# A change to a kernel

A Trainium2 kernel in raw Bass. Each change is traced through the code before it is run; then its result is given, and at the end why.

## The inputs

From the reference program:

~~~python
kernel_name = 'mk_flamingo_gated_d2_seqx_r4_d90d05'
~~~

The reference program's inputs, by name, type and shape:

~~~text
x: float32 [16, 256, 256]
ctx_1024: float32 [16, 256, 256]
g_xattn: float32 [2]
g_ffn: float32 [2]
L0_xattn_Wq_w: float32 [256, 256]
L0_xattn_Wq_b: float32 [256]
L0_xattn_Wk_w: float32 [256, 256]
L0_xattn_Wk_b: float32 [256]
L0_xattn_Wv_w: float32 [256, 256]
L0_xattn_Wv_b: float32 [256]
L0_xattn_Wo_w: float32 [256, 256]
L0_xattn_Wo_b: float32 [256]
L0_xattn_pos_emb: float32 [16, 64]
L0_ffn_gate_w: float32 [8, 256]
L0_ffn_gate_b: float32 [8]
L0_ffn_w1: float32 [8, 512, 256]
L0_ffn_b1: float32 [8, 512]
L0_ffn_w3: float32 [8, 512, 256]
L0_ffn_b3: float32 [8, 512]
L0_ffn_w2: float32 [8, 256, 256]
L0_ffn_b2: float32 [8, 256]
L0_ffn_sw1: float32 [512, 256]
L0_ffn_sb1: float32 [512]
L0_ffn_sw3: float32 [512, 256]
L0_ffn_sb3: float32 [512]
L0_ffn_sw2: float32 [256, 256]
L0_ffn_sb2: float32 [256]
L1_xattn_w_q: float32 [256, 256]
L1_xattn_b_q: float32 [256]
L1_xattn_w_kv: float32 [256, 512]
L1_xattn_b_kv: float32 [512]
L1_xattn_w_out: float32 [256, 256]
L1_xattn_b_out: float32 [256]
L1_ffn_Wq: float32 [256, 256]
L1_ffn_bq: float32 [256]
L1_ffn_Wk: float32 [256, 256]
L1_ffn_bk: float32 [256]
L1_ffn_Wv: float32 [256, 256]
L1_ffn_bv: float32 [256]
L1_ffn_Wp: float32 [256, 256]
L1_ffn_bp: float32 [256]
L1_ffn_Wr: float32 [15, 256]
L1_ffn_br: float32 [15]
L1_ffn_Ws: float32 [2, 256]
L1_ffn_bs: float32 [2]
L1_ffn_temperature: float32 [16, 1, 1]
L1_ffn_query_embedding: float32 [16, 1, 16]
~~~

## The kernel

This version passes the check below. Parts that the changes do not touch are left out, as marked.

~~~python
from contextlib import ExitStack
from itertools import chain
import concourse.bass as bass
from concourse import mybir
F32 = mybir.dt.float32
BF16 = mybir.dt.bfloat16
F16 = mybir.dt.float16
I16 = mybir.dt.int16
U32 = mybir.dt.uint32
ALU = mybir.AluOpType
ACT = mybir.ActivationFunctionType
AX = mybir.AxisListType
P = 128
D = 256
S = 256
B = 16
H = 16
HD = D // H
HB = 2 * HD
HG = P // HD
NC = D // P
NT = S // P
E = 8
NE = E + 1
F = 256
NPOS = 64
EPS = 1e-5
ALPHA = 1.702
LIMIT = 7.0
FLOOR = 2.0 ** -16 - 0.5
SCALE = 64.0
RESET = -1e9
INV_SQRT_HD = HD ** -0.5
MOVES = (32, 16, 8, 4, 2, 1)
TOP = 3
NG = H + 1
RING = 6
STACKS = tuple(a + b for a in ("k_", "q_") for b in ("first", "second", "stack_psum", "stack"))
ATT = ("qT_psum", "k_psum", "v_psum", "v_ready", "q_psum") + STACKS + (
             "scores", "max_ready", "maxT_psum", "maxT_ready", "scoresT", "pT_ready", "pv_done",
       "oH_ready", "heads_psum", "o_ready", "oT_psum", "oT_ready", "y_done")
LN = ("loads", "var_ready", "rstd_ready", "xn_ready", "xT_psum", "xT_ready")
GROUP_LOADS = ("first_loads", "second_loads", "third_loads")
SEMS = (["loads", *GROUP_LOADS, "stores", "transposed", "first", "evacuated", "consts", "step", "pool_step", "dve_core", "dve_side"]
        + ["core_" + n for n in LN + STACKS + (
            "ctxT_psum", "ctxT_ready", "k_psum", "v_psum", "v_ready", "q_psum", "q_ready",
            "offset_psum", "offset_ready", "scores", "scores_copied", "gates", "c", "shift", "shift_copied", "masks",
            "rises", "rest", "table", "moved", "slope", "steps", "partial", "z_ready", "exp", "pT_psum",
            "pT_ready", "pv_done", "o_ready")]
        + ["tail_" + n for n in ("ctxT_psum", "ctxT_ready", "heads_psum", "o_ready", "oT_psum", "oT_ready", "y_done")]
        + ["ffn_" + n for n in LN[1:] + (
            "x_first", "x_second", "logits", "max_ready", "exp", "cw_ready", "cwT_psum", "cwT_ready", "init", "h1_done",
            "h3_done", "h1_ready", "u_ready", "g_ready", "tanh", "a_ready", "y_done", "acc")]
        + ["cross_" + n for n in LN[1:] + ATT]
        + ["gated_" + n for n in LN[1:] + ATT + ("norm_ready", "rnorm_ready", "q_done", "logits", "glog", "gexp",
                                                 "x_ready")])
PHASES = [0.5] * (H + 1) + [1.4] * (H + 1)
PIECE_TIMES = [4] * (4 + 2 * NE) + [2] * 2 + [6] * 4 + PHASES + [5] * 3 + [3.5] * 7 + PHASES + [4] * 4
PER_BATCH = {
    "loads": 64, "stores": 32, "core_loads": 64, "core_var_ready": 1, "core_rstd_ready": 1, "core_xn_ready": 2,
    "core_xT_psum": 1, "core_xT_ready": 1, "core_k_first": 2, "core_k_second": 2, "core_k_stack_psum": 4,
    "core_k_stack": 4, "core_q_first": 2, "core_q_second": 2, "core_q_stack_psum": 4, "core_q_stack": 4,
    "core_ctxT_psum": 1, "core_ctxT_ready": 1, "core_k_psum": 1, "core_v_psum": 1, "core_v_ready": 1,
    "core_q_psum": 1, "core_q_ready": 2, "core_offset_psum": 1, "core_offset_ready": 1, "tail_ctxT_psum": 1,
    "tail_ctxT_ready": 1, "tail_heads_psum": 2, "tail_o_ready": 2, "tail_oT_psum": 1, "tail_oT_ready": 1,
    "tail_y_done": 1, "ffn_var_ready": 1, "ffn_rstd_ready": 1, "ffn_xn_ready": 2, "ffn_xT_psum": 1,
    "ffn_xT_ready": 1, "ffn_x_first": 2, "ffn_x_second": 2, "ffn_logits": 1, "ffn_max_ready": 1, "ffn_exp": 2,
    "ffn_cw_ready": 1, "ffn_cwT_psum": 1, "ffn_cwT_ready": 1, "ffn_init": 2, "ffn_h1_done": 18, "ffn_h3_done": 18,
    "ffn_h1_ready": 36, "ffn_u_ready": 36, "ffn_g_ready": 9, "ffn_tanh": 9, "ffn_a_ready": 9, "ffn_y_done": 9,
    "ffn_acc": 18, "cross_var_ready": 1, "cross_rstd_ready": 1, "cross_xn_ready": 2, "cross_xT_psum": 1,
    "cross_xT_ready": 1, "cross_k_psum": 1, "cross_v_psum": 1, "cross_v_ready": 1, "cross_q_psum": 1,
    "cross_k_first": 2, "cross_k_second": 2, "cross_k_stack_psum": 4, "cross_k_stack": 4, "cross_q_first": 2,
    "cross_q_second": 2, "cross_q_stack_psum": 4, "cross_q_stack": 4, "cross_scores": 16, "cross_max_ready": 9,
    "cross_maxT_psum": 1, "cross_maxT_ready": 1, "cross_scoresT": 16, "cross_pT_ready": 16, "cross_pv_done": 4,
    "cross_oH_ready": 4, "cross_heads_psum": 2, "cross_o_ready": 2, "cross_oT_psum": 1, "cross_oT_ready": 1,
    "cross_y_done": 1, "gated_var_ready": 1, "gated_rstd_ready": 1, "gated_xn_ready": 2, "gated_xT_psum": 1,
    "gated_xT_ready": 1, "gated_qT_psum": 1, "gated_k_psum": 1, "gated_v_psum": 1, "gated_v_ready": 1,
    "gated_q_psum": 1, "gated_k_first": 2, "gated_k_second": 2, "gated_k_stack_psum": 4, "gated_k_stack": 4,
    "gated_q_first": 2, "gated_q_second": 2, "gated_q_stack_psum": 4, "gated_q_stack": 4, "gated_scores": 16,
    "gated_max_ready": 9, "gated_maxT_psum": 1, "gated_maxT_ready": 1, "gated_scoresT": 16, "gated_pT_ready": 16,
    "gated_pv_done": 4, "gated_oH_ready": 4, "gated_heads_psum": 2, "gated_o_ready": 2, "gated_oT_psum": 1,
    "gated_oT_ready": 1, "gated_y_done": 1, "gated_norm_ready": 1, "gated_rnorm_ready": 1, "gated_q_done": 1,
    "gated_logits": 1, "gated_glog": 1, "gated_gexp": 1, "gated_x_ready": 1,
}
LAG = 3
PIECES = [0] * H
for at in range(len(PIECE_TIMES)):
    PIECES[int((sum(PIECE_TIMES[:at]) + PIECE_TIMES[at] / 2) * H / sum(PIECE_TIMES))] += 1
FIRST = [(2 * n + 1) // 3 for n in PIECES]
AHEAD = [1, 1, 0, 1, 1, 2] + [1] * (H - 6)
G = B * H
SLOTS = G + H + LAG
def side_pieces(s):
    return (PIECES[(s - LAG) % H], FIRST[(s - LAG) % H]) if s >= H + LAG else (0, 0)
def ahead_pieces(s):
    return AHEAD[s % H] if s >= 5 and s < G + 5 else 0
def raised_by(b):
    return {name: b * n for name, n in PER_BATCH.items()}
class Kernel:
    pass
class Norm:
    pass
class Attention:
    def __init__(self, wq, wk, wv, wo, bq, bk, bv, tbo):
        self.wq, self.wk, self.wv, self.wo = wq, wk, wv, wo
        self.bq, self.bk, self.bv, self.tbo = bq, bk, bv, tbo
def zero(nc, k):
    nc.gpsimd.sem_clear(range(k.sem[SEMS[0]].num, k.sem[SEMS[-1]].num + 1))
    nc.all_engine_barrier()
def stepper(eng, sem):
    count = [0]
    def step(ins, wait=True):
        count[0] += 1
        ins.then_inc(sem, 1)
        if wait:
            eng.wait_ge(sem, count[0])
        return count[0]
    return step
def transpose_weights(nc, k, groups, small_loads=()):
    sem = k.sem
    blocks, after = [], {}
    for g, group in enumerate(groups):
        after[len(blocks)] = g
        for _, destinations, view in group:
            blocks += [(dst, view) for dst in destinations]
    with nc.Block() as block:
        @block.sync
        def _(sp):
            n = 0
            for g, group in enumerate(groups):
                for src, destinations, _ in group:
                    rows = len(destinations)
                    sp.dma_start(k.stage[:, n:n + rows, :], src.rearrange("(r p) n -> p r n", p=P))\
                        .then_inc(sem[GROUP_LOADS[g]], 16)
                    n += rows
            for dst, src in small_loads:
                sp.dma_start(dst, src).then_inc(sem["loads"], 16)
            if small_loads:
                sp.wait_ge(sem["loads"], 16 * len(small_loads))
        @block.tensor
        def _(pe):
            for n in range(len(blocks)):
                if n in after:
                    pe.wait_ge(sem[GROUP_LOADS[after[n]]], 16 * len(groups[after[n]]))
                if n >= 8:
                    pe.wait_ge(sem["evacuated"], n - 7)
                for c in range(NC):
                    last = nc.tensor.transpose(k.bank[n % 8][:, c * P:(c + 1) * P],
                                               k.stage[:, n, c * P:(c + 1) * P], k.ident[:])
                last.then_inc(sem["transposed"], 1)
        def source(n):
            src = k.bank[n % 8][:, 0:D].rearrange("p (c r) -> p c r", c=NC)
            return src.rearrange("p c (j t) -> p c t j", t=2) if blocks[n][1] == "parity" else src
        @block.scalar
        def _(act):
            for n, (dst, view) in enumerate(blocks):
                if view == "parity":
                    act.wait_ge(sem["transposed"], n + 1)
                    nc.scalar.activation(dst[0], source(n), ACT.Copy, scale=SCALE).then_inc(sem["first"], 1)
        @block.vector
        def _(dve):
            firsts = 0
            for n, (dst, view) in enumerate(blocks):
                src = source(n)
                if view == "parity":
                    firsts += 1
                    dve.wait_ge(sem["first"], firsts)
                    for par in range(2):
                        last = nc.vector.scalar_tensor_tensor(dst[1][:, :, par, :], src[:, :, par, :], SCALE,
# ... lines 170 to 173 left out
                if view == "half":
                    nc.vector.tensor_scalar(dst, src, 0.5, None, ALU.mult).then_inc(sem["evacuated"], 1)
                else:
                    nc.vector.tensor_copy(dst, src).then_inc(sem["evacuated"], 1)
    zero(nc, k)
def norm_vector(nc, k, dve, step, n, p, at):
    sem = k.sem
    for t in range(NT):
        step(nc.vector.bn_stats(n.stats[:, t, :], n.x[:, t, :]))
        step(nc.vector.bn_aggr(n.mean_var[:, t, :], n.stats[:, t, :]))
    nc.vector.tensor_scalar(n.var[:], n.mean_var[:, :, 1], EPS, None, ALU.add).then_inc(sem[p + "var_ready"], 1)
    dve.wait_ge(sem[p + "rstd_ready"], at[p + "rstd_ready"] + 1)
    for t in range(NT):
        nc.vector.tensor_scalar(n.xn[:, t, :], n.x[:, t, :], n.mean_var[:, t, 0:1], n.rstd[:, t:t + 1],
                                ALU.subtract, ALU.mult).then_inc(sem[p + "xn_ready"], 1)
def norm_pool(nc, k, pool, n, p, at):
    pool.wait_ge(k.sem[p + "var_ready"], at[p + "var_ready"] + 1)
    nc.gpsimd.tensor_tensor(n.rstd[:], n.var[:], k.neghalf[:, 0:NT], ALU.pow)\
        .then_inc(k.sem[p + "rstd_ready"], 1)
def transpose_tokens(nc, k, bank, src):
    for c in range(NC):
        for t in range(NT):
            last = nc.tensor.transpose(bank[:, c * S + t * P:c * S + (t + 1) * P],
                                       src[:, t, c * P:(c + 1) * P], k.ident[:])
    return last
def whole(tile):
    return tile[:, :, :].rearrange("p a b -> p (a b)")
def feature_projection(nc, w, src, bank):
    for g in range(NC):
        for c in range(NC):
            last = nc.tensor.matmul(bank[:, g * S:(g + 1) * S], w[:, c, g * P:(g + 1) * P], src[:, c, :],
                                    start=(c == 0), stop=(c == NC - 1))
    return last
def token_projection(nc, w, src, bank):
    for t in range(NT):
        for c in range(NC):
            last = nc.tensor.matmul(bank[:, t * D:(t + 1) * D], src[:, c, t * P:(t + 1) * P], w[:, c, :],
                                    start=(c == 0), stop=(c == NC - 1))
    return last
def first_part(nc, bank, bias, parts, signal):
    for g in range(NC):
        src = bank[:, g * S:(g + 1) * S]
        if bias is None:
            ins = nc.scalar.activation(parts[:, 0, g, :], src, ACT.Copy)
        else:
            ins = nc.scalar.activation(parts[:, 0, g, :], src, ACT.Identity, bias=bias[:, g:g + 1])
        ins.then_inc(signal, 1)
def second_part(nc, bank, bias, parts, signal):
    for g in range(NC):
        src = bank[:, g * S:(g + 1) * S]
        nc.vector.scalar_tensor_tensor(parts[:, 1, g, :], src, 0.0 if bias is None else bias[:, g:g + 1],
                                       parts[:, 0, g, :], ALU.add, ALU.subtract).then_inc(signal, 1)
def stack_pair(nc, k, order, parts, m, bank):
    r = slice(HB * m, HB * (m + 1))
    for c in range(NC):
        for n in range(2):
            last = nc.tensor.matmul(bank[:, c * S:(c + 1) * S], k.select[r, order, n, :], parts[r, n, c, :],
                                    start=(n == 0), stop=(n == 1))
    return last
def copy_stacks(nc, act, m, bank, stack, done, signal, before):
    act.wait_ge(done, before + m + 1)
    nc.scalar.activation(stack[:, m::P // HB, :], bank[:].rearrange("p (c s) -> p c s", c=NC), ACT.Copy)\
        .then_inc(signal, 1)
def stack_of(h):
    pair = h % HG // 2
    return h // HG * (P // HB) + pair, slice(64 * (h % 2), 64 * (h % 2 + 1))
def scores(nc, h, queries, keys, bank):
    n, r = stack_of(h)
    for t in range(NT):
        last = nc.tensor.matmul(bank[:, t * S:(t + 1) * S], queries[r, n, t * P:(t + 1) * P], keys[r, n, :],
                                start=True, stop=True)
    return last
def out_rows(h):
    return slice(32 * (h % 4), 32 * (h % 4 + 1)), h // 4
def weigh_four(nc, v, width, pT, g, bank, group):
    for c in range(NT):
        for h in range(4 * g, 4 * g + 4):
            rows, _ = out_rows(h)
            last = nc.tensor.matmul(bank[rows, group * S:(group + 1) * S], v[:, c, h * width:h * width + 32],
                                    pT[h % len(pT)][:, c, :], start=(c == 0), stop=(c == NT - 1),
                                    tile_position=(0, 32 * (h % 4)))
    return last
def heads_to_tokens(nc, k, t, bank, src):
    for g in range(H // 4):
        last = nc.tensor.transpose(bank[:, g * P:(g + 1) * P], src[:, g, t * P:(t + 1) * P], k.ident[:])
    return last
def ahead_tensor(nc, k, pe, b):
    at = raised_by(b)
# ... lines 262 to 281 left out
    for t in range(NT):
        for g in range(NC):
            last = nc.tensor.matmul(bank[:, t * H + g * HG:t * H + (g + 1) * HG],
                                    k.core_qT[:, g, t * P:(t + 1) * P], k.first[:], start=True, stop=True)
    last.then_inc(sem["core_offset_psum"], 1)
    yield
# ... lines 288 to 300 left out
def core_tensor(nc, k, pe, side, ahead):
    sem = k.sem
    def raw(g):
        b, h = divmod(g, H)
        if g >= 1:
            pe.wait_ge(sem["core_scores_copied"], (NT + 1) * g)
        if h < HG and h % 2 == 0:
            pe.wait_ge(sem["core_k_stack"], P // HB * b + h // 2 + 1)
            pe.wait_ge(sem["core_q_stack"], P // HB * b + h // 2 + 1)
        scores(nc, h, k.core_queries, k.core_keys, k.bank[0]).then_inc(sem["core_scores"], 1)
    def table(g):
        if g >= 1:
            pe.wait_ge(sem["core_slope"], g)
        n, r = stack_of(g % H)
        for t in range(NT):
            last = nc.tensor.matmul(k.bank[1][:, t * S:(t + 1) * S], k.core_queries[r, n, t * P:(t + 1) * P],
                                    k.table[r, :], start=True, stop=True)
        last.then_inc(sem["core_table"], 1)
    def values(n):
        pe.wait_ge(sem["core_pT_ready"], 4 * n + 4)
        if n % (H // 4) == 0:
            pe.wait_ge(sem["core_v_ready"], n // (H // 4) + 1)
        weigh_four(nc, k.core_v, HD, k.core_pT, n % (H // 4), k.bank[3], 0).then_inc(sem["core_pv_done"], 1)
    raw(0)
    table(0)
    raw(1)
    for s in range(SLOTS):
        pieces, first = side_pieces(s)
        if 6 <= s < G + 3 and s % 4 == 2:
            values((s - 6) // 4)
        for _ in range(first):
            next(side)
        g = s - 2
        if 0 <= g < G:
            pe.wait_ge(sem["core_exp"], NT * (g + 1))
            if g >= 1:
                pe.wait_ge(sem["core_pT_ready"], g)
            if g >= 4 and g % 4 == 0:
                pe.wait_ge(sem["core_o_ready"], g // 4)
            transpose_tokens(nc, k, k.bank[3], k.core_prob).then_inc(sem["core_pT_psum"], 1)
        if s + 2 < G:
            raw(s + 2)
        for _ in range(pieces - first):
            next(side)
        if s + 1 < G:
            table(s + 1)
        for _ in range(ahead_pieces(s)):
            next(ahead, None)
def ahead_scalar(nc, k, act, b):
    at = raised_by(b)
    sem = k.sem
    bank = k.bank[2]
    act.wait_ge(sem["core_ctxT_psum"], at["core_ctxT_psum"] + 1)
    nc.scalar.activation(whole(k.core_ctxT), bank[:], ACT.Copy).then_inc(sem["core_ctxT_ready"], 1)
    yield
    yield
    act.wait_ge(sem["core_xT_psum"], at["core_xT_psum"] + 1)
    nc.scalar.activation(whole(k.core_norm.xT), bank[:], ACT.Copy).then_inc(sem["core_xT_ready"], 1)
    yield
    act.wait_ge(sem["core_k_psum"], at["core_k_psum"] + 1)
    first_part(nc, bank, k.bk_cope, k.core_k_parts, sem["core_k_first"])
    yield
    act.wait_ge(sem["core_q_psum"], at["core_q_psum"] + 1)
    for g in range(NC):
        nc.scalar.activation(k.core_qT[:, g, :], bank[:, g * S:(g + 1) * S], ACT.Identity,
                             bias=k.bq_cope[:, g:g + 1]).then_inc(sem["core_q_ready"], 1)
    first_part(nc, bank, k.bq_cope, k.core_q_parts, sem["core_q_first"])
    yield
    act.wait_ge(sem["core_offset_psum"], at["core_offset_psum"] + 1)
    nc.scalar.activation(k.core_offset[:, b % 2, :], bank[:, 0:NT * H], ACT.Copy)\
        .then_inc(sem["core_offset_ready"], 1)
    yield
    for m in range(P // HB):
        if b >= 1:
            act.wait_ge(sem["core_table"], H * (b - 1) + HG + 2 * m + 2)
        copy_stacks(nc, act, m, bank, k.core_keys, sem["core_k_stack_psum"], sem["core_k_stack"],
                    at["core_k_stack_psum"])
        yield
        copy_stacks(nc, act, m, bank, k.core_queries, sem["core_q_stack_psum"], sem["core_q_stack"],
                    at["core_q_stack_psum"])
        yield
    yield
    yield
def core_scalar(nc, k, act, side, ahead):
    sem = k.sem
    def gates(g):
        act.wait_ge(sem["core_scores"], g + 1)
        if g >= 1:
            act.wait_ge(sem["core_c"], g)
            act.wait_ge(sem["core_gates"], g)
        gate = k.gate[:, :, 0:S]
        nc.scalar.activation(gate, k.bank[0][:].rearrange("p (t s) -> p t s", t=NT), ACT.Tanh,
                             scale=-0.5 * INV_SQRT_HD).then_inc(sem["core_scores_copied"], 1)
        act.wait_ge(sem["core_scores_copied"], (NT + 1) * g + 1)
        nc.scalar.activation(gate, gate, ACT.Identity, scale=0.5, bias=k.half[:]).then_inc(sem["core_gates"], 1)
    def keep_scores(g):
        b, h = divmod(g, H)
        if g >= 3:
            act.wait_ge(sem["core_partial"], g - 2)
        for t in range(NT):
            nc.scalar.activation(k.core_scores[:, g % 3, t, :], k.bank[0][:, t * S:(t + 1) * S], ACT.Identity,
                                 bias=k.core_offset[:, b % 2, t * H + h:t * H + h + 1])\
                .then_inc(sem["core_scores_copied"], 1)
    def whole_part(g):
        act.wait_ge(sem["core_c"], g + 1)
        if g >= 1:
            act.wait_ge(sem["core_masks"], g)
            act.wait_ge(sem["core_rises"], g)
        nc.scalar.activation(k.shift[:, :, 0:S], k.c[:, :, 0:S], ACT.Identity, bias=k.floor[:])\
            .then_inc(sem["core_shift"], 1)
    gates(0)
    keep_scores(0)
    whole_part(0)
    for s in range(SLOTS):
        pieces, first = side_pieces(s)
        if s < G:
            act.wait_ge(sem["core_shift"], s + 1)
            if s >= 1:
                act.wait_ge(sem["core_rest"], s)
            nc.scalar.activation(k.shift16[:], k.shift[:, :, 0:S], ACT.Copy).then_inc(sem["core_shift_copied"], 1)
        if s + 1 < G:
            gates(s + 1)
            keep_scores(s + 1)
        g = s - 2
        if 0 <= g < G:
            b, h = divmod(g, H)
            act.wait_ge(sem["core_z_ready"], NT * (g + 1))
            if g >= 1:
                act.wait_ge(sem["core_pT_psum"], g)
            for t in range(NT):
                nc.scalar.activation(k.core_prob[:, t, :], k.steps[:, g % 2, t, :], ACT.Exp,
                                     bias=k.negmax[:, g % 2, t:t + 1], scale=-1.0,
                                     accum_out=k.core_sums[:, b % 2, t, h:h + 1]).then_inc(sem["core_exp"], 1)
        if 6 <= s < G + 3 and s % 4 == 2:
            n = (s - 6) // 4
            act.wait_ge(sem["core_pv_done"], n + 1)
            if n >= H // 4:
                act.wait_ge(sem["tail_heads_psum"], NT * (n // (H // 4)))
            nc.scalar.activation(k.core_oH[:, n % (H // 4), :], k.bank[3][:, 0:S], ACT.Copy)\
                .then_inc(sem["core_o_ready"], 1)
        for _ in range(first):
            next(side)
        if 0 <= g < G:
            act.wait_ge(sem["core_pT_psum"], g + 1)
            if g >= 4:
                act.wait_ge(sem["core_pv_done"], g // 4)
            nc.scalar.activation(whole(k.core_pT[g % 4]), k.bank[3][:], ACT.Copy)\
                .then_inc(sem["core_pT_ready"], 1)
        for _ in range(pieces - first):
            next(side)
        if s < G:
            act.wait_ge(sem["core_moved"], s + 1)
            if s >= 1:
                act.wait_ge(sem["core_steps"], 2 * s)
            nc.scalar.activation(whole(k.slope), k.bank[1][:], ACT.Copy).then_inc(sem["core_slope"], 1)
        if s + 1 < G:
            whole_part(s + 1)
        for _ in range(ahead_pieces(s)):
            next(ahead, None)
def ahead_pool(nc, k, pool, b):
    yield
    norm_pool(nc, k, pool, k.core_norm, "core_", raised_by(b))
    for _ in range(15):
        yield
def core_pool(nc, k, pool, side, ahead):
    sem = k.sem
    for s in range(SLOTS):
        g = s - 1
        if 0 <= g < G:
            if s < G:
# ... lines 471 to 482 left out
            pool.wait_ge(sem["core_shift_copied"], s + 1)
            if s >= 1:
                pool.wait_ge(sem["core_steps"], 2 * s)
            nc.gpsimd.tensor_tensor(k.neg_rest[:], k.shift16[:], k.c[:, :, 0:S], ALU.subtract)\
                .then_inc(sem["core_rest"], 1)
        if 0 <= g < G:
            pool.wait_ge(sem["core_steps"], 2 * g + 2)
            nc.gpsimd.tensor_tensor(k.partial[:], k.partial[:], k.core_scores[:, g % 3], ALU.add)\
                .then_inc(sem["core_partial"], 1)
            pool.wait_ge(sem["core_partial"], g + 1)
        if s < G:
            pool.wait_ge(sem["core_rest"], s + 1)
        for _ in range(side_pieces(s)[0]):
            next(side)
        for _ in range(ahead_pieces(s)):
            next(ahead, None)
def ahead_vector(nc, k, dve, step, b):
    at = raised_by(b)
    sem = k.sem
    yield
    dve.wait_ge(sem["core_loads"], at["core_loads"] + 16 * 2 * NT)
    norm_vector(nc, k, dve, step, k.core_norm, "core_", at)
    yield
    yield
    dve.wait_ge(sem["core_k_first"], at["core_k_first"] + NC)
# ... lines 508 to 512 left out
    for _ in range(10):
# ... lines 514 to 518 left out
def core_vector(nc, k, dve, step, side, ahead):
    sem = k.sem
    flat = "p t s -> p (t s)"
    def scan(g):
        dve.wait_ge(sem["core_gates"], g + 1)
        if g >= 1:
            dve.wait_ge(sem["core_rest"], g)
            dve.wait_ge(sem["core_shift_copied"], g)
            dve.wait_ge(sem["core_rises"], g)
        nc.vector.tensor_tensor_scan(
            k.c[:].rearrange(flat)[:, ::-1], k.gate[:].rearrange(flat)[:, ::-1],
            k.cap[:].rearrange(flat)[:, ::-1], 0.0, ALU.add, ALU.max).then_inc(sem["core_c"], 1)
    def rises(g):
        dve.wait_ge(sem["core_shift"], g + 1)
        if g >= 2:
            dve.wait_ge(sem["core_steps"], 2 * (g - 2) + 1)
        nc.vector.tensor_tensor(k.rises[:, g % 2], k.shift[:, :, 1:S + 1], k.shift[:, :, 0:S], ALU.is_equal)\
            .then_inc(sem["core_rises"], 1)
    def head_sums(b):
        dve.wait_ge(sem["core_exp"], NT * H * (b + 1))
        step(nc.vector.reciprocal(k.core_rsum[:], k.core_sums[:, b % 2]))
    tab = k.bank[1][:].rearrange("p (t s) -> p t s", t=NT)
    scan(0)
    for s in range(SLOTS):
        pieces, _ = side_pieces(s)
        if s >= H + LAG and s % H == LAG:
            head_sums(s // H - 1)
        if s < G:
            dve.wait_ge(sem["core_shift"], s + 1)
            for n, b in enumerate(MOVES):
                last = nc.vector.tensor_scalar(k.masks[:, n], k.shift[:, :, 0:S], b, None, ALU.bitwise_and)
            last.then_inc(sem["core_masks"], 1)
            rises(s)
            for n, b in enumerate(MOVES):
                if n == 0:
                    dve.wait_ge(sem["core_table"], s + 1)
                    dve.wait_ge(sem["core_masks"], s + 1)
                else:
                    dve.wait_ge(sem["dve_core"], moved)
                move = nc.vector.copy_predicated(tab[:, :, 0:S - b], k.masks[:, n, :, 0:S - b], tab[:, :, b:S])
                if b > 1:
                    moved = step(move, wait=False)
                else:
                    move.then_inc(sem["core_moved"], 1)
        if s + 1 < G:
            scan(s + 1)
        for _ in range(pieces):
            next(side)
        g = s - 1
        if 0 <= g < G:
            dve.wait_ge(sem["core_steps"], 2 * g + 1)
            z = k.steps[:, g % 2]
            summed = step(nc.vector.tensor_tensor_scan(z.rearrange(flat)[:, ::-1], k.keep[:].rearrange(flat)[:, ::-1],
                                                       z.rearrange(flat)[:, ::-1], 0.0, ALU.mult, ALU.add),
                          wait=False)
            dve.wait_ge(sem["core_partial"], g + 1)
            dve.wait_ge(sem["dve_core"], summed)
            for t in range(NT):
                nc.vector.tensor_tensor_reduce(
                    out=z[:, t, :], in0=z[:, t, :], in1=k.partial[:, t, :], scale=-INV_SQRT_HD,
                    scalar=3e38, op0=ALU.add, op1=ALU.min, accum_out=k.negmax[:, g % 2, t:t + 1])\
                    .then_inc(sem["core_z_ready"], 1)
            dve.wait_ge(sem["core_z_ready"], NT * (g + 1))
        for _ in range(ahead_pieces(s)):
            next(ahead, None)
def side_tensor(nc, k, pe, b):
    at = raised_by(b)
    sem = k.sem
    n = k.norm
    pe.wait_ge(sem["core_o_ready"], (b + 1) * H // 4)
    if b >= 1:
        pe.wait_ge(sem["gated_glog"], b)
    for t in range(NT):
        heads_to_tokens(nc, k, t, k.bank[4 + t], k.core_oH).then_inc(sem["tail_heads_psum"], 1)
    yield
    pe.wait_ge(sem["tail_o_ready"], at["tail_o_ready"] + NT)
# ... lines 595 to 613 left out
    def up(m):
        e, par = divmod(m, 2)
        if m == 0:
            pe.wait_ge(sem["ffn_x_second"], at["ffn_x_second"] + NC)
        for w, bank, signal in ((k.w1, 4, "ffn_h1_done"), (k.w3, 5 + m % 2, "ffn_h3_done")):
            if bank == 4 and m >= 1:
                pe.wait_ge(sem["ffn_h1_ready"], at["ffn_h1_ready"] + 2 * m)
            if bank != 4 and m >= 2:
                pe.wait_ge(sem["ffn_u_ready"], at["ffn_u_ready"] + 2 * (m - 1))
            for f in range(2):
                for n, (c, a, b) in enumerate(products):
                    last = nc.tensor.matmul(k.bank[bank][:, f * S:(f + 1) * S],
                                            w[:, e, a, c, par, f * P:(f + 1) * P], k.x_parts[:, b, c, :],
                                            start=(n == 0), stop=(n == len(products) - 1))
            last.then_inc(sem[signal], 1)
    def down(e):
        pe.wait_ge(sem["ffn_a_ready"], at["ffn_a_ready"] + e + 1)
        if e == 0:
            pe.wait_ge(sem["ffn_init"], at["ffn_init"] + 2)
        else:
            pe.wait_ge(sem["ffn_acc"], at["ffn_acc"] + 2 * e)
        for t in range(NT):
            for f in range(2):
                last = nc.tensor.matmul(k.bank[7][:, t * D:(t + 1) * D], k.a[:, e % 2, f, t * P:(t + 1) * P],
                                        k.w2[:, e, f, :], start=(f == 0), stop=(f == 1))
        last.then_inc(sem["ffn_y_done"], 1)
# ... lines 640 to 644 left out
    for t in range(NT):
        last = nc.tensor.transpose(k.bank[7][0:NE, t * P:(t + 1) * P], k.cw[:, t, :], k.ident[:])
    last.then_inc(sem["ffn_cwT_psum"], 1)
    yield
    up(2)
    pe.wait_ge(sem["ffn_cwT_ready"], at["ffn_cwT_ready"] + 1)
    for t in range(NT):
        last = nc.tensor.matmul(k.bank[7][:, t * D:(t + 1) * D], k.cwT[0:NE, t * P:(t + 1) * P],
                                k.b2[0:NE, :], start=True, stop=True)
    last.then_inc(sem["ffn_init"], 1)
    yield
    up(3)
    down(0)
    yield
    for e in range(2, NE):
        up(2 * e)
        yield
        up(2 * e + 1)
        down(e - 1)
        yield
    down(NE - 1)
    yield
    yield
    yield from attention_tensor(nc, k, pe, "cross", at)
    yield from attention_tensor(nc, k, pe, "gated", at)
def side_scalar(nc, k, act, b):
    at = raised_by(b)
# ... lines 672 to 684 left out
    def first_linear(m):
        e, par = divmod(m, 2)
        act.wait_ge(sem["ffn_h1_done"], at["ffn_h1_done"] + m + 1)
        if m >= 2:
            act.wait_ge(sem["ffn_u_ready"], at["ffn_u_ready"] + 2 * (m - 1))
        for f in range(2):
            nc.scalar.activation(k.h1[:, m % 2, f, :], k.bank[4][:, f * S:(f + 1) * S], ACT.Identity,
                                 bias=k.b1[:, par, f, e:e + 1], scale=SCALE ** -2)\
                .then_inc(sem["ffn_h1_ready"], 1)
# ... lines 694 to 699 left out
    yield
    for e in range(NE):
        if e >= 1:
            first_linear(2 * e)
            if e == 1:
                act.wait_ge(sem["ffn_cwT_psum"], at["ffn_cwT_psum"] + 1)
                nc.scalar.activation(k.cwT[0:NE, :], k.bank[7][0:NE, 0:S], ACT.Copy)\
                    .then_inc(sem["ffn_cwT_ready"], 1)
            yield
# ... lines 709 to 716 left out
def side_pool(nc, k, pool, b):
    at = raised_by(b)
    yield
    yield
    norm_pool(nc, k, pool, k.norm, "ffn_", at)
    for _ in range(2 + 2 * NE + 2):
        yield
    for kind in ("cross", "gated"):
# ... lines 725 to 727 left out
        if kind == "gated":
            yield
            pool.wait_ge(k.sem[p + "norm_ready"], at[p + "norm_ready"] + 1)
            nc.gpsimd.tensor_tensor(k.rnorm[:], k.sumsq[:], k.neghalf[:], ALU.pow)\
                .then_inc(k.sem[p + "rnorm_ready"], 1)
        for _ in range((5 if kind == "gated" else 3) + 2 * H + (6 if kind == "gated" else 5)):
            yield
def side_vector(nc, k, dve, step, b):
    at = raised_by(b)
# ... lines 737 to 757 left out
    def hidden(m):
        e, par = divmod(m, 2)
        dve.wait_ge(sem["ffn_h3_done"], at["ffn_h3_done"] + m + 1)
        for f in range(2):
            dve.wait_ge(sem["ffn_h1_ready"], at["ffn_h1_ready"] + 2 * m + f + 1)
            nc.vector.scalar_tensor_tensor(k.u[:, par, f, :], k.bank[5 + m % 2][:, f * S:(f + 1) * S],
                                           k.b3[:, par, f, e:e + 1], k.h1[:, m % 2, f, :],
                                           ALU.add, ALU.mult).then_inc(sem["ffn_u_ready"], 1)
        dve.wait_ge(sem["ffn_u_ready"], at["ffn_u_ready"] + 2 * m + 2)
    both = "p f s -> p (f s)"
    def gate_part(e):
        hidden(2 * e)
        if e >= 1:
            dve.wait_ge(sem["ffn_a_ready"], at["ffn_a_ready"] + e)
        nc.vector.tensor_scalar(k.eg, k.u[:, 0].rearrange(both), LIMIT, None, ALU.min)\
            .then_inc(sem["ffn_g_ready"], 1)
    def linear_part(e):
        hidden(2 * e + 1)
        step(nc.vector.tensor_scalar(k.el, k.u[:, 1].rearrange(both), -LIMIT, LIMIT, ALU.max, ALU.min), wait=False)
        dve.wait_ge(sem["ffn_tanh"], at["ffn_tanh"] + e + 1)
        step(nc.vector.scalar_tensor_tensor(k.eg, k.eth, 1.0, k.eg, ALU.add, ALU.mult))
        if e >= 2:
            dve.wait_ge(sem["ffn_y_done"], at["ffn_y_done"] + e - 1)
        nc.vector.scalar_tensor_tensor(k.a[:, e % 2].rearrange(both), k.el, 1.0, k.eg,
                                       ALU.add, ALU.mult).then_inc(sem["ffn_a_ready"], 1)
    def accumulate(e):
        dve.wait_ge(sem["ffn_y_done"], at["ffn_y_done"] + e + 1)
        for t in range(NT):
            nc.vector.scalar_tensor_tensor(k.acc[:, t, :], k.bank[7][:, t * D:(t + 1) * D],
                                           k.cw[:, t, e:e + 1], k.acc[:, t, :], ALU.mult, ALU.add)\
                .then_inc(sem["ffn_acc"], 1)
        dve.wait_ge(sem["ffn_acc"], at["ffn_acc"] + 2 * e + 2)
# ... lines 790 to 817 left out
    yield
    for e in range(2, NE):
        gate_part(e)
        yield
# ... lines 822 to 824 left out
    yield
    accumulate(NE - 1)
    step(nc.vector.scalar_tensor_tensor(whole(k.norm.x), whole(k.acc), k.tanh_g[:, 2:3], whole(k.norm.x),
                                        ALU.mult, ALU.add))
# ... lines 829 to 831 left out
def add_to_x(nc, k, step, bank, scale, bias_row):
    x = k.norm.x
    step(nc.vector.scalar_tensor_tensor(whole(x), bank[:], scale, whole(x), ALU.mult, ALU.add))
    step(nc.vector.tensor_tensor(x[:], x[:], bias_row[:].unsqueeze(1).broadcast_to([P, NT, D]), ALU.add))
def attention_tensor(nc, k, pe, kind, at):
# ... lines 837 to 840 left out
    def keys_and_values(src):
        feature_projection(nc, w.wk, src, k.bank[5]).then_inc(sem[p + "k_psum"], 1)
        token_projection(nc, w.wv, src, k.bank[6]).then_inc(sem[p + "v_psum"], 1)
    def key_stacks():
        pe.wait_ge(sem[p + "k_second"], at[p + "k_second"] + NC)
        pe.wait_ge(sem[p + "v_ready"], at[p + "v_ready"] + 1)
        for m in range(P // HB):
            if m >= 2:
                pe.wait_ge(sem[p + "k_stack"], at[p + "k_stack"] + m - 1)
            stack_pair(nc, k, 1, k.k_parts, m, k.bank[5 + m % 2]).then_inc(sem[p + "k_stack_psum"], 1)
# ... lines 851 to 856 left out
    if kind == "gated":
        token_projection(nc, w.wq, n.xT, k.bank[7]).then_inc(sem[p + "q_psum"], 1)
        keys_and_values(n.xT)
    else:
        feature_projection(nc, w.wq, n.xT, k.bank[7]).then_inc(sem[p + "q_psum"], 1)
    yield
    if kind == "gated":
# ... lines 864 to 868 left out
        transpose_tokens(nc, k, k.bank[4], k.qn).then_inc(sem[p + "qT_psum"], 1)
    else:
        key_stacks()
    yield
# ... lines 873 to 892 left out
    def weigh_values(g):
        pe.wait_ge(sem[p + "pT_ready"], at[p + "pT_ready"] + 4 * g + 4)
        if g >= 2:
            pe.wait_ge(sem[p + "oH_ready"], at[p + "oH_ready"] + g - 1)
        weigh_four(nc, k.v, HD + 1, k.pT, g, k.bank[4], g % 2).then_inc(sem[p + "pv_done"], 1)
    pe.wait_ge(sem[p + "maxT_ready"], at[p + "maxT_ready"] + 1)
    for h in range(H):
# ... lines 900 to 907 left out
        last.then_inc(sem[p + "scoresT"], 1)
        if h >= 4 and h % 4 == 0:
            weigh_values(h // 4 - 1)
        yield
# ... lines 912 to 931 left out
def attention_scalar(nc, k, act, kind, at):
# ... lines 933 to 935 left out
    def keys():
        act.wait_ge(sem[p + "k_psum"], at[p + "k_psum"] + 1)
        first_part(nc, k.bank[5], w.bk, k.k_parts, sem[p + "k_first"])
    def key_stacks():
        for m in range(P // HB):
            copy_stacks(nc, act, m, k.bank[5 + m % 2], k.keys, sem[p + "k_stack_psum"], sem[p + "k_stack"],
                        at[p + "k_stack_psum"])
# ... lines 943 to 947 left out
    if kind == "gated":
        keys()
    else:
        act.wait_ge(sem[p + "q_psum"], at[p + "q_psum"] + 1)
        first_part(nc, k.bank[7], w.bq, k.q_parts, sem[p + "q_first"])
# ... lines 953 to 973 left out
    def values(g):
        act.wait_ge(sem[p + "pv_done"], at[p + "pv_done"] + g + 1)
        nc.scalar.activation(k.oH[:, g, :], k.bank[4][:, g % 2 * S:(g % 2 + 1) * S], ACT.Copy)\
            .then_inc(sem[p + "oH_ready"], 1)
# ... lines 978 to 1120 left out
            def core_loads(b):
                if b >= 1:
                    sp.wait_ge(sem["core_offset_psum"], b)
                    sp.wait_ge(sem["core_q_stack_psum"], P // HB * b)
                for t in range(NT):
                    sp.dma_start(k.core_ctx[:, t, :], k.ctx_rows(b, t)).then_inc(sem["core_loads"], 16)
                    sp.dma_start(k.core_norm.x[:, t, :], k.x_rows(b, t)).then_inc(sem["core_loads"], 16)
            def store(b):
                sp.wait_ge(sem["gated_x_ready"], b + 1)
                for t in range(NT):
                    sp.dma_start(k.out_rows(b, t), k.norm.x[:, t, :]).then_inc(sem["stores"], 16)
                sp.wait_ge(sem["stores"], 16 * NT * (b + 1))
# ... lines 1133 to 1147 left out
        def _(pool):
            side = chain.from_iterable(side_pool(nc, k, pool, b) for b in range(B))
            ahead = chain.from_iterable(ahead_pool(nc, k, pool, b) for b in range(B))
            for _ in range(sum(AHEAD)):
                next(ahead)
            core_pool(nc, k, pool, side, ahead)
        @block.tensor
        def _(pe):
            side = chain.from_iterable(side_tensor(nc, k, pe, b) for b in range(B))
            ahead = chain.from_iterable(ahead_tensor(nc, k, pe, b) for b in range(B))
            for _ in range(sum(AHEAD)):
                next(ahead)
            core_tensor(nc, k, pe, side, ahead)
        @block.scalar
        def _(act):
            side = chain.from_iterable(side_scalar(nc, k, act, b) for b in range(B))
            ahead = chain.from_iterable(ahead_scalar(nc, k, act, b) for b in range(B))
            for _ in range(sum(AHEAD)):
                next(ahead)
            core_scalar(nc, k, act, side, ahead)
        @block.vector
        def _(dve):
            side_step = stepper(dve, sem["dve_side"])
            core_step = stepper(dve, sem["dve_core"])
            side = chain.from_iterable(side_vector(nc, k, dve, side_step, b) for b in range(B))
            ahead = chain.from_iterable(ahead_vector(nc, k, dve, core_step, b) for b in range(B))
            for _ in range(sum(AHEAD)):
                next(ahead)
            core_vector(nc, k, dve, core_step, side, ahead)
    zero(nc, k)
def build(nc, x, ctx_in, g_xattn, g_ffn, Wq0, bq0, Wk0, bk0, Wv0, bv0, Wo0, bo0, pos_emb,
# ... lines 1179 to 1181 left out
    with ExitStack() as ctx:
        k = Kernel()
        k.stack = ctx
        def sb(name, shape, dt=F32):
            return k.stack.enter_context(nc.sbuf_tensor(name, shape, dt))
        k.sem = {name: ctx.enter_context(nc.semaphore(name)) for name in SEMS}
        k.banks = ctx.enter_context(nc.psum_tensor("banks", [P, 8, 512], F32))
# ... lines 1189 to 1210 left out
        k.first = sb("first", [P, HG])
# ... lines 1212 to 1313 left out
        def expert_group(a1, a3, a2, at):
            half = P // 2
            group = []
            for dst, src in ((k.w1, a1), (k.w3, a3)):
                group.append((src, [[dst[:, at, part, :, :, r * half:(r + 1) * half]
                                     .rearrange("p e c t j -> p (e c) t j") for part in range(2)]
                                    for r in range(2 * F // P)], "parity"))
            group.append((a2, [k.w2[:, at, :, r * P:(r + 1) * P].rearrange("p e f n -> p (e f) n")
                               for r in range(D // P)], "half"))
            return group
# ... lines 1324 to 1362 left out
            def _(act):
                step = stepper(act, sem["dve_side"])
                step(nc.scalar.activation(k.tanh_g[:], k.g_raw[:], ACT.Tanh))
                act.wait_ge(sem["consts"], 1)
                step(nc.scalar.activation(k.temp_tmp[:, 1, :], k.temp_tmp[:, 0, :], ACT.Exp, scale=-1.0))
                step(nc.scalar.activation(k.temp_tmp[:, 2, :], k.temp_tmp[:, 1, :], ACT.Ln, bias=1.0))
            @block.tensor
            def _(pe):
                for n, w in enumerate((k.wo_cope, k.wo_cross)):
                    for c in range(NC):
                        last = nc.tensor.matmul(k.bank[n][:, 0:D], k.bv_raw[:, n, c:c + 1].broadcast_to([P, P]),
                                                w[:, c, :], start=(c == 0), stop=(c == NC - 1))
                last.then_inc(sem["transposed"], 1)
# ... lines 1376 to 1402 left out
            def _(pe):
                for n in range(2):
                    for par in range(2):
                        for f in range(2):
                            at = (2 * n + par) * 2 + f
                            src = k.bias_rows[:, n, :].rearrange("e (f j t) -> e t f j", f=2, t=2)[:, par, f, :]
                            nc.tensor.transpose(k.bank[0][:, at * 16:at * 16 + NE], src, k.ident[0:NE, 0:NE])
                for c in range(NC):
                    last = nc.tensor.transpose(k.bank[2][:, c * 32:(c + 1) * 32],
                                               k.small_rows[:, c * P:(c + 1) * P], k.ident[0:32, 0:32])
                last.then_inc(sem["transposed"], 1)
            @block.vector
            def _(dve):
                dve.wait_ge(sem["transposed"], 1)
                src = k.bank[0][:, 0:128].rearrange("p (m e) -> p m e", e=16)
                for n, (dst, scale) in enumerate(((k.b1, 1.0 / SCALE), (k.b3, SCALE))):
                    nc.vector.tensor_scalar(dst[:].rearrange("p t f e -> p (t f) e"),
                                            src[:, 4 * n:4 * n + 4, 0:NE], scale, None, ALU.mult)
                src = k.bank[2][:, 0:64].rearrange("p (c n) -> p c n", c=NC)
                nc.vector.tensor_copy(k.wgate[:], src[:, :, 0:E])
                nc.vector.tensor_copy(k.wrs[:], src[:, :, E:E + NG])
# ... lines 1424 to 1448 left out
        def norm(name, x, xn, xT):
            n = Norm()
            n.x, n.xn, n.xT = x, xn, xT
            n.stats = sb(name + "stats", [P, NT, 6])
            n.mean_var = sb(name + "mean_var", [P, NT, 2])
            n.var = sb(name + "var", [P, NT])
            n.rstd = sb(name + "rstd", [P, NT])
            return n
# ... lines 1457 to 1505 left out
            def _(dve):
                nc.vector.memset(k.gate[:, :, S:S + 1], RESET)
                nc.vector.memset(k.shift[:, :, S:S + 1], 0)
                nc.vector.memset(v_heads[:, :, :, HD:HD + 1], 1.0)
                nc.vector.memset(k.v[:, :, H * (HD + 1):], 0.0)
                nc.vector.memset(k.core_v[:, :, D:], 0.0)
                nc.vector.memset(k.cw[:, :, E:NE], 1.0)
        zero(nc, k)
        all_batches(nc, k)
_INS = ['x', 'ctx_1024', 'g_xattn', 'g_ffn', 'L0_xattn_Wq_w', 'L0_xattn_Wq_b', 'L0_xattn_Wk_w', 'L0_xattn_Wk_b',
# ... lines 1516 to 1521 left out
def kernel(**inputs):
# ... lines 1523 to 1528 left out
    for name in _INS:
        a = _np.ascontiguousarray(inputs[name])
        arrays[f"in_{name}"] = a
        args.append(nc.dram_tensor(f"in_{name}", a.shape, _mybir.dt.from_np(a.dtype), kind="ExternalInput").ap())
    out = nc.dram_tensor("out_0", (B, S, D), F32, kind="ExternalOutput").ap()
# ... lines 1534 to 1536 left out
~~~

## The check

Each version is built for the chip and then run in the instruction-level simulator with its race detector on. The run must end, and the outputs must be finite and agree with the reference within bounds. A version can fail by a data race, a semaphore race, a deadlock, NaN or inf, wrong values, a read of memory that it has not written, or a refusal by the build. The simulator fills memory that was never written with NaN and refuses most reads of bytes that still belong to an earlier tile.

## Change 1, to the kernel above

~~~diff
--- before.py
+++ after.py
@@ -54,8 +54,6 @@
         + ["cross_" + n for n in LN[1:] + ATT]
         + ["gated_" + n for n in LN[1:] + ATT + ("norm_ready", "rnorm_ready", "q_done", "logits", "glog", "gexp",
                                                  "x_ready")])
-PHASES = [0.5] * (H + 1) + [1.4] * (H + 1)
-PIECE_TIMES = [4] * (4 + 2 * NE) + [2] * 2 + [6] * 4 + PHASES + [5] * 3 + [3.5] * 7 + PHASES + [4] * 4
 PER_BATCH = {
     "loads": 64, "stores": 32, "core_loads": 64, "core_var_ready": 1, "core_rstd_ready": 1, "core_xn_ready": 2,
     "core_xT_psum": 1, "core_xT_ready": 1, "core_k_first": 2, "core_k_second": 2, "core_k_stack_psum": 4,
@@ -82,18 +80,24 @@
     "gated_oT_ready": 1, "gated_y_done": 1, "gated_norm_ready": 1, "gated_rnorm_ready": 1, "gated_q_done": 1,
     "gated_logits": 1, "gated_glog": 1, "gated_gexp": 1, "gated_x_ready": 1,
 }
-LAG = 3
-PIECES = [0] * H
-for at in range(len(PIECE_TIMES)):
-    PIECES[int((sum(PIECE_TIMES[:at]) + PIECE_TIMES[at] / 2) * H / sum(PIECE_TIMES))] += 1
-FIRST = [(2 * n + 1) // 3 for n in PIECES]
-AHEAD = [1, 1, 0, 1, 1, 2] + [1] * (H - 6)
+LAG = 4
+MAXIMA = ("0" + 4 * "2" + 4 * "3" + 4 * "4" + 4 * "6" + "6", 5 * "F" + 12 * "M" + "L")
+PLAN = [("136", "FMM"), ("245", "FFM"), ("135", "FFM"), ("135", "FFM"), ("135", "FFM"), ("1245", "FFFM"),
+        ("1245", "FFML"), ("1346", "FFML"), MAXIMA, (12 * "5", 5 * "F" + 7 * "L"), ("00000346", "FFFFFMMM"),
+        ("346", "FMM"), ("046", "FMM"), MAXIMA, (14 * "5", 6 * "F" + 8 * "L"), ("000346", "FFFMML"), ("1", "F")]
+AHEAD = [1, 1, 1, 1, 1, 1, 0, 0, 2, 1, 1, 1, 2, 1, 1, 1]
 G = B * H
-SLOTS = G + H + LAG
+SLOTS = G + H + LAG + 1
+def side_plan(s):
+    b, q = divmod(s - H - LAG, H)
+    rest = PLAN[H] if q == 0 and 1 <= b <= B else ("", "")
+    new = PLAN[q] if 0 <= b < B else ("", "")
+    return rest[0] + new[0], rest[1] + new[1]
 def side_pieces(s):
-    return (PIECES[(s - LAG) % H], FIRST[(s - LAG) % H]) if s >= H + LAG else (0, 0)
+    groups = side_plan(s)[1]
+    return groups.count("F"), groups.count("M"), groups.count("L")
 def ahead_pieces(s):
-    return AHEAD[s % H] if s >= 5 and s < G + 5 else 0
+    return AHEAD[s % H] if s >= 8 else 0
 def raised_by(b):
     return {name: b * n for name, n in PER_BATCH.items()}
 class Kernel:
@@ -325,7 +329,7 @@
     table(0)
     raw(1)
     for s in range(SLOTS):
-        pieces, first = side_pieces(s)
+        first, middle, final = side_pieces(s)
         if 6 <= s < G + 3 and s % 4 == 2:
             values((s - 6) // 4)
         for _ in range(first):
@@ -340,10 +344,12 @@
             transpose_tokens(nc, k, k.bank[3], k.core_prob).then_inc(sem["core_pT_psum"], 1)
         if s + 2 < G:
             raw(s + 2)
-        for _ in range(pieces - first):
+        for _ in range(middle):
             next(side)
         if s + 1 < G:
             table(s + 1)
+        for _ in range(final):
+            next(side)
         for _ in range(ahead_pieces(s)):
             next(ahead, None)
 def ahead_scalar(nc, k, act, b):
@@ -412,7 +418,7 @@
     keep_scores(0)
     whole_part(0)
     for s in range(SLOTS):
-        pieces, first = side_pieces(s)
+        first, middle, final = side_pieces(s)
         if s < G:
             act.wait_ge(sem["core_shift"], s + 1)
             if s >= 1:
@@ -446,7 +452,7 @@
                 act.wait_ge(sem["core_pv_done"], g // 4)
             nc.scalar.activation(whole(k.core_pT[g % 4]), k.bank[3][:], ACT.Copy)\
                 .then_inc(sem["core_pT_ready"], 1)
-        for _ in range(pieces - first):
+        for _ in range(middle):
             next(side)
         if s < G:
             act.wait_ge(sem["core_moved"], s + 1)
@@ -455,6 +461,8 @@
             nc.scalar.activation(whole(k.slope), k.bank[1][:], ACT.Copy).then_inc(sem["core_slope"], 1)
         if s + 1 < G:
             whole_part(s + 1)
+        for _ in range(final):
+            next(side)
         for _ in range(ahead_pieces(s)):
             next(ahead, None)
 def ahead_pool(nc, k, pool, b):
@@ -492,7 +500,7 @@
             pool.wait_ge(sem["core_partial"], g + 1)
         if s < G:
             pool.wait_ge(sem["core_rest"], s + 1)
-        for _ in range(side_pieces(s)[0]):
+        for _ in range(sum(side_pieces(s))):
             next(side)
         for _ in range(ahead_pieces(s)):
             next(ahead, None)
@@ -534,14 +542,17 @@
             dve.wait_ge(sem["core_steps"], 2 * (g - 2) + 1)
         nc.vector.tensor_tensor(k.rises[:, g % 2], k.shift[:, :, 1:S + 1], k.shift[:, :, 0:S], ALU.is_equal)\
             .then_inc(sem["core_rises"], 1)
+    def some_pieces(places, n):
+        for _ in range(places.count(str(n))):
+            next(side)
     def head_sums(b):
         dve.wait_ge(sem["core_exp"], NT * H * (b + 1))
         step(nc.vector.reciprocal(k.core_rsum[:], k.core_sums[:, b % 2]))
     tab = k.bank[1][:].rearrange("p (t s) -> p t s", t=NT)
     scan(0)
     for s in range(SLOTS):
-        pieces, _ = side_pieces(s)
-        if s >= H + LAG and s % H == LAG:
+        places = side_plan(s)[0]
+        if H + LAG <= s < SLOTS - 1 and s % H == LAG:
             head_sums(s // H - 1)
         if s < G:
             dve.wait_ge(sem["core_shift"], s + 1)
@@ -558,12 +569,15 @@
                 move = nc.vector.copy_predicated(tab[:, :, 0:S - b], k.masks[:, n, :, 0:S - b], tab[:, :, b:S])
                 if b > 1:
                     moved = step(move, wait=False)
+                    some_pieces(places, n)
                 else:
                     move.then_inc(sem["core_moved"], 1)
+        else:
+            for n in range(len(MOVES) - 1):
+                some_pieces(places, n)
         if s + 1 < G:
             scan(s + 1)
-        for _ in range(pieces):
-            next(side)
+        some_pieces(places, len(MOVES) - 1)
         g = s - 1
         if 0 <= g < G:
             dve.wait_ge(sem["core_steps"], 2 * g + 1)
@@ -579,6 +593,7 @@
                     scalar=3e38, op0=ALU.add, op1=ALU.min, accum_out=k.negmax[:, g % 2, t:t + 1])\
                     .then_inc(sem["core_z_ready"], 1)
             dve.wait_ge(sem["core_z_ready"], NT * (g + 1))
+        some_pieces(places, len(MOVES))
         for _ in range(ahead_pieces(s)):
             next(ahead, None)
 def side_tensor(nc, k, pe, b):
~~~

### Trace

1. The diff, hunk by hunk.
 - `PHASES` and `PIECE_TIMES` go.
 - `LAG` becomes 4. `MAXIMA`, `PLAN` and a new `AHEAD` replace `PIECES`/`FIRST`. `SLOTS` becomes G+H+LAG+1 = 277. `side_plan` is new, `side_pieces` returns three counts, and `ahead_pieces` starts at s = 8 with no upper limit.
 - `core_tensor` and `core_scalar`: first, middle and final groups (F, M, L). L comes after `table(s + 1)` on the tensor engine and after `whole_part(s + 1)` on the scalar engine.
 - `core_pool`: the sum of the three counts.
 - `core_vector`: pieces at places 0 to 4 between the `copy_predicated` moves on bank 1, 5 after `scan(s + 1)`, 6 after the z block. `head_sums` gets an upper bound.
 No instruction, operand, buffer or semaphore is added; only the order within each queue changes.

2. Piece counts. The old list had 22+2+4+34+3+7+34+4 = 110 pieces per batch. `PLAN` lengths are 3×5 = 15, 4×3 = 12 (27), MAXIMA 1+16+1 = 18 (45), 12 (57), 8 (65), 3 (68), 3 (71), 18 (89), 14 (103), 6 (109), 1 (110). The group strings have the same lengths: MAXIMA 5+12+1 = 18, then 5+7 = 12, 8, 3, 3, 18, 6+8 = 14, 6, 1. Every engine advances by 110, so no `next(side)` runs dry.

3. Ends of the side schedule. At s = 19, divmod(-1, 16) gives b = -1, so nothing runs. At s = 20, b = 0, q = 0: `PLAN[0]`. At s = 36, b = 1, q = 0: places "1"+"136", groups "F"+"FMM"; batch 0's piece 110 comes first because the chain yields it first. At s = 275, b = 15, q = 15. At s = 276, b = 16, q = 0: only `PLAN[16]`. Slot 276 exists in range(277). `head_sums` runs at 20, 36, ..., 260 for b = 0..15; 276 also has s%16 = 4, but `s < SLOTS - 1` excludes it, so there is no wait for a seventeenth batch. The ends close.

4. Ahead counts. 6+0+0+2+3+2+3 = 16, equal to the 16 yields of `ahead_scalar` (1 ctxT, 3 xT, 4 k, 5 q, 6 offset, 7 to 14 the stacks, 15, 16). Batch 1 runs pieces 1,2 at s = 8; 3, 4, 5 at 9, 10, 11; 6,7 at 12; 8 to 10 at 13 to 15; 11 to 16 at 16 to 21. Batch 2 starts at 24. The last piece falls at s = 247; afterwards `next(ahead, None)` does nothing.

5. Are the stacks ready for `raw`? `raw(16)` at s = 14 waits for `core_k_stack` and `core_q_stack` 5; pieces 7 and 8 are at 12 and 13. `raw(18)` at 16 needs pieces 9, 10 (14, 15). `raw(20)` at 18 needs 11, 12 (16, 17). `raw(22)` at 20 needs 13, 14 (18, 19). Each lies in an earlier slot of the tensor queue, so no wait precedes its own producer. In the other direction `copy_stacks` waits for `core_table` 10+2m, given by `table(9+2m)` at s = 8+2m: 8 against 12, 14 against 18 for m = 3. Closed both ways.

6. Offset and values. `core_offset` for batch 1 is written at s = 12 and first read by `keep_scores(16)` at s = 15. The tensor wait that orders the bank 2 reuse is not printed; later pieces still precede the reader as before. `values(4)` at s = 22 waits for `core_v_ready` 2, and batch 1's last ahead piece is at 21. The exact piece of the v copy is left out, but all 16 have been issued by then.

7. Does placing vector pieces before `core_moved` make a cycle? In slot s, scalar slope waits for `core_moved` s+1, and tensor `table(s+1)` waits for `core_slope` s+1. Both precede L. A vector piece at places 0 to 4 that needs an L piece would therefore hang. All L's: entry 6 "1245"/"FFML" pairs L with 5; entry 7 pairs it with 6; both MAXIMA pair the last "6" with L; entry 9 is all 5; entry 14 is all 5; entry 15 "000346"/"FFFMML" pairs it with 6. No place below 5 has an L.

8. Places 5 and 6 against L. Scalar L follows `whole_part(s+1)`, which waits for `core_c` s+2, raised by `scan(s+1)` before place 5. Tensor L needs slope, hence only moves already issued. Neither needs the z block, so place 5 may wait for L.

9. F and M against the vector engine. Scalar F follows gates, `keep_scores` and exp of g = s-2, whose z block is in vector slot s-1. M follows the pT copy, which needs the tensor transposes after F, needing exp. `raw(s+2)` needs `core_scores_copied` from the scalar part before F. Hence F and M are reachable while the vector engine stands between moves. Tensor and scalar share group strings that run F, M, L in order, so a piece needing an equal or earlier piece finds it in no later group.

10. Do printed pieces only look back? `up(m)` needs `ffn_u_ready` 2(m-1), vector work of m-2; `hidden(m)` needs `ffn_h3_done` and `ffn_h1_ready` of the same m; `down(e-1)` needs `ffn_a_ready` e, an earlier piece. `down(8)` is piece 23, `accumulate(8)` the next. The attention pieces' deciding lines are partly left out in attention_tensor, attention_scalar and attention_vector, so the same alignment is not proved there.

11. Pool. Its pieces come after `core_rest` s+1 and `core_partial` s, which need scalar shift16 of slot s and earlier slots' work as far as printed (part of core_pool is left out). A vector norm at place 3 waiting for `rstd_ready` does not block the pool from getting there.

12. Does a piece between moves disturb bank 1 or counts? Printed side work uses banks 4 to 7, core 0 to 3. `moved` counts `dve_core`; side pieces step `dve_side`; the next move still waits for `moved`. For s ≥ G the `else` branch runs places 0 to 4, so none is skipped. The Trainium skill warns that a same-engine VectorE read-after-write needs a semaphore; the move chain keeps its own.

13. Tail buffers. Scalar's `core_oH` write for n = 4 at s = 22 waits for `tail_heads_psum` 2, raised by tensor F at s = 20. `core_sums[0]` is rewritten from slot 34 and read at 20, ordered through `core_z_ready`. The sync order of all_batches is partly left out; store(0) can follow slot 36 while ahead batch 3 starts at 40 (formerly 34 and 37), so that margin does not shrink.

14. Weighing. No certain fault was met. The riskiest change is vector pieces ahead of `core_moved`; the rule that every L sits at place 5 or 6 closes it for the printed waits. The residual risk is a deadlock from an unseen attention dependency. The forecast is a pass.

Verdict before the run: it passes the check (chance of passing: 88 in 100).

### Result

The version passed the check. It also gave the right result on a Trainium2 chip.

## Why change 1 passed

A near version deadlocked:

~~~text
DeadlockException: Deadlock detected!
simulate(): machine quiescent with 6 timeline(s) still parked — deadlock:
  The program has branches, so an instruction said to be still to come may never run.
  Core 0: DVE is stuck at I-55091 (Reciprocal, kernel.py:550): core_exp (Sem151) is 512 and must be >= 544. Everything found on this core that adds to it has run; ACT I-38428 (Activation, kernel.py:437) is the last in program order.
[cut]
~~~

From that version to this one:

~~~diff
--- before.py
+++ after.py
@@ -553,5 +553,5 @@
     for s in range(SLOTS):
         places = side_plan(s)[0]
-        if s >= H + LAG and s % H == LAG:
+        if H + LAG <= s < SLOTS - 1 and s % H == LAG:
             head_sums(s // H - 1)
         if s < G:
~~~

The extra slot is the easiest place to break. `SLOTS = G + H + LAG + 1` gives 277, so the loop reaches s = 276, where `PLAN[H]` runs the last piece of batch 15. But 276 % 16 is 4, equal to the new `LAG`, so the vector engine's test for `head_sums` would match once more, with 276 // 16 - 1 = 16: a batch that does not exist. `head_sums` would wait for `core_exp` at NT * H * 17 = 544, while 256 heads times 2 raise it only to 512.

The near version has exactly that. Its message shows DVE stuck at a `Reciprocal`, `core_exp` at 512, needing 544, with everything found that adds to it already run. The only differing line is the condition; `H + LAG <= s < SLOTS - 1 and s % H == LAG` leaves out 276 and keeps 20, 36, ..., 260, one per batch 0 to 15. The rule, from the code and the message, is that a wait must not exceed the increments the program issues.

The other risk is a vector piece placed between the `copy_predicated` moves. Scalar and tensor L pieces follow `core_moved`. In `PLAN` every L is paired with place 5 or 6, after the last move, so that cycle does not form.

The trace in hindsight. Step 3 decided it: it runs slot 276 and finds the `s < SLOTS - 1` exclusion, the line the near version lacks. Steps 7 to 9 close the piece placement.

One step is false. Step 4: "the last piece falls at s = 247". Batch 15 starts at 8 + 16 × 14 = 232 and its 16 pieces end at s = 245.

Steps 6, 10, 11 and 13 rested in part on left-out lines: the bank 2 reuse wait, the attention pieces, part of `core_pool`, and the order of the loads and stores in all_batches. The pass settles those doubts for the simulator, and the correct chip run shows a right result there, without naming the unseen lines that order them.

To carry over. When a software-pipelined loop gains a slot or its lag changes, run the new last slot through every modulo-triggered call and compare its wait target with the total increments issued. When pieces move between steps of one engine's queue, check that none needs a group queued behind a later step.
